# A change to a kernel

A Trainium2 kernel in Tile. Each change is traced through the code before it is run; then its result is given, and at the end why.

## The inputs

The reference program's inputs, by name, type and shape:

~~~text
x: float32 [16, 256, 256]
ctx_1024: float32 [16, 256, 256]
mask_BxS2_bk1: bool [16, 256]
L0_attn_A: float32 [64, 64]
L0_attn_Bm: float32 [256, 64]
L0_attn_W_imp: float32 [256, 64]
L0_attn_W_router: float32 [64, 256]
L0_attn_compress: float32 [64, 256, 128]
L0_attn_K: float32 [8192, 128]
L0_attn_V: float32 [8192, 256]
L0_xattn_Wq: float32 [256, 1024]
L0_xattn_Wkv: float32 [256, 2048]
L0_xattn_Wo: float32 [1024, 256]
L0_xattn_bo: float32 [256]
L0_ffn_controller: float32 [256, 32, 4]
L0_ffn_f1: float32 [256, 32, 4, 32]
L0_ffn_bias: float32 [32, 4, 32]
L0_ffn_f2: float32 [32, 4, 32, 256]
~~~

## The kernel

This version passes the check below.

~~~python
from contextlib import ExitStack
from functools import partial
import concourse.bass as bass
import concourse.tile as tile
from concourse import mybir
from concourse._compat import with_exitstack
F32 = mybir.dt.float32
FR = mybir.dt.float32r
BF = mybir.dt.bfloat16
U32 = mybir.dt.uint32
U8 = mybir.dt.uint8
AF = mybir.ActivationFunctionType
ALU = mybir.AluOpType
AX = mybir.AxisListType
PSUM = bass.MemoryType.PSUM
DRAM = bass.MemoryType.DRAM
B, S, D, T = 16, 256, 256, 4096
NT = T // 128
R, NC, NK, SD = 128, 64, 8192, 64
H, DH = 16, 64
NQ = 6
E5 = 148.4131591025766
EM5 = 0.006737946999085467
@with_exitstack
def decoder(ctx, tc, x, xT, cT, mT, A, AT, Bm, WiT, WrT, comp, KT, V, Wq, Wkv, Wo, bo,
            ctl, f1, fb, f2, ident, tie, bd4, out):
    nc = tc.nc
    vec, act, pool, pe, sp = nc.vector, nc.scalar, nc.gpsimd, nc.tensor, nc.sync
    def mm3(ps, lh, ll, rh, rl, start, stop):
        pe.matmul(ps, lh, rh, start=start, stop=False)
        pe.matmul(ps, lh, rl, start=False, stop=False)
        return pe.matmul(ps, ll, rh, start=False, stop=stop)
    cst = ctx.enter_context(tc.tile_pool(name="cst", bufs=1))
    dr = ctx.enter_context(tc.tile_pool(name="dr", bufs=1, space=DRAM))
    idt = cst.tile([128, 128], F32, name="idt")
    sp.dma_start(idt, ident)
    mhalf = cst.tile([128, 1], F32, name="mhalf")
    pool.memset(mhalf, -0.5)
    scd = dr.tile([128, 4096], F32, name="scd")
    wks = dr.tile([128, 2, 2, 2048], F32, name="wks")
    x1d = [dr.tile([256, D], F32, name=f"x1d{b}") for b in range(B)]
    x1td = [dr.tile([128, 2, S], F32, name=f"x1td{b}") for b in range(B)]
    khd = [dr.tile([2, 64, H, S], F32, name=f"khd{p}") for p in range(B // 2)]
    vsd = [dr.tile([512, 1024], F32, name=f"vsd{p}") for p in range(B // 2)]
    x2d = [dr.tile([256, D], F32, name=f"x2d{b}") for b in range(B)]
    pmd = [dr.tile([128, 256], F32, name=f"pmd{b}") for b in range(B)]
    qd = [dr.tile([4, 128, 512], F32, name=f"qd{b}") for b in range(NQ)]
    zd = [dr.tile([8, 256], F32, name=f"zd{m}") for m in range(2 * B)]
    def ln_stats(y, sm):
        st = sm.tile([128, 6], F32, name="ln_st", tag="ln_st")
        vec.bn_stats(st, y)
        mv = sm.tile([128, 2], F32, name="ln_mv", tag="ln_mv")
        vec.bn_aggr(mv, st)
        rs = sm.tile([128, 1], F32, name="ln_rs", tag="ln_rs")
        pool.tensor_scalar(rs, mv[:, 1:2], 1e-5, None, ALU.add)
        pool.tensor_tensor(rs, rs, mhalf, ALU.pow)
        return mv, rs
    def ln_apply(dst, y, st):
        vec.tensor_scalar(dst, y, st[0][:, 0:1], st[1], ALU.subtract, ALU.mult)
    def layernorm(dst, y, sm):
        ln_apply(dst, y, ln_stats(y, sm))
    def split(hdst, ldst, f):
        act.copy(hdst, f)
        pool.tensor_tensor(ldst, f, hdst, ALU.subtract)
    sc = cst.tile([128, 2, 128], F32, name="sc")
    xb = cst.tile([128, 2, 256], F32, name="xb")
    def load_xb(b):
        sp.dma_start(xb, xT[:, b * 256:(b + 1) * 256].rearrange("(c p) s -> p c s", p=128))
    def load_sc(b, src):
        v = src.rearrange("(q c b) (k r) -> c b q k r", c=2, b=B, r=128)
        return [sp.dma_start(sc[:, dc, :], v[dc, b]) for dc in range(2)][1]
    def routing(KTh, KTl):
        with ExitStack() as es:
            ent = lambda **k: es.enter_context(tc.tile_pool(**k))
            p1 = ent(name="p1", bufs=1)
            cp = ent(name="cmp", bufs=5)
            kp = ent(name="kst", bufs=2)
            ps_c = ent(name="ps_c", bufs=2, space=PSUM)
            ps_r = ent(name="ps_r", bufs=2, space=PSUM)
            ps_a = ent(name="ps_a", bufs=1, space=PSUM)
            ps_s = ent(name="ps_s", bufs=2, space=PSUM)
            bank = lambda p, tag: p.tile([128, 512], F32, name=tag, tag=tag)
            Tk = p1.tile([128, 2, 2, 64], F32, name="sq")
            for a in range(2):
                sp.dma_start(Tk[0:64, 0, a], A)
                sp.dma_start(Tk[0:64, 1, a], AT)
            for a in range(2):
                sp.dma_start(Tk[64:128, 0, a], A)
            bm = p1.tile([128, 2, 64], F32, name="bm")
            sp.dma_start(bm, Bm.rearrange("(c p) n -> p c n", p=128))
            wr = p1.tile([128, 2, 64], F32, name="wr")
            sp.dma_start(wr, WrT.rearrange("(c p) n -> p c n", p=128))
            xf = p1.tile([128, 8, 2, 512], F32, name="xf")
            xl = xf.rearrange("p g c t -> p (g c t)")
            for g in range(8):
                sp.dma_start(xf[:, g], xT[:, g * 512:(g + 1) * 512].rearrange("(c p) t -> p c t", p=128))
            wit = p1.tile([64, 256], F32, name="wit")
            sp.dma_start(wit, WiT)
            hpm = p1.tile([128, 2, 16, 32], F32, name="hpm")
            pool.memset(hpm, 0.0)
            w2 = p1.tile([128, 32], F32, name="w2")
            pool.memset(w2, 0.0)
            def load_comp(c, cf=None):
                if cf is None:
                    cf = cp.tile([128, 2048], F32, name="cf")
                sp.dma_start(cf, comp[:, c * 2048:(c + 1) * 2048])
                cfs.append(cf)
            cfs = []
            for c in range(5):
                load_comp(c)
            sq = [Tk]
            for k in range(7):
                t0 = sq[-1]
                ps = bank(ps_c, "chain")
                pe.matmul(ps[:, 0:128], t0[0:64, 1], t0[0:64, 0].rearrange("p a e -> p (a e)"), start=True, stop=True)
                pe.matmul(ps[:, 128:256], t0[0:64, 0], t0[0:64, 1].rearrange("p a e -> p (a e)"), start=True, stop=True)
                t1 = p1.tile([128, 2, 2, 64], F32, name=f"sq{k}")
                vec.tensor_copy(t1, ps[:, 0:256].rearrange("p (x a e) -> p x a e", x=2, a=2))
                sq.append(t1)
            sk = []
            for k in range(4):
                p, pp = sq[2 * k], sq[2 * k + 1]
                t = p1.tile([128, 2, 64], F32, name=f"sk{k}")
                ps = bank(ps_a, "hps")
                pe.matmul(ps[0:64, 0:64], pp[0:64, 1, 0], p[0:64, 0, 0], start=True, stop=True)
                act.copy(t[0:64, 0], ps[0:64, 0:64])
                act.copy(t[64:128, 0], pp[64:128, 0, 0])
                act.copy(t[0:64, 1], p[0:64, 0, 0])
                act.copy(t[64:128, 1], idt[64:128, 64:128])
                sk.append(t)
            u = p1.tile([128, 2048], F32, name="u0")
            for g in range(8):
                ps = bank(ps_s, "scp")
                for dc in range(2):
                    for a in range(2):
                        pe.matmul(ps[a * 64:(a + 1) * 64, 0:256], bm[:, dc, :], xf[:, g, dc, a::2],
                                  start=(dc == 0), stop=(dc == 1))
                (vec.tensor_copy if g % 2 else act.copy)(u[:, g * 256:(g + 1) * 256], ps[:, 0:256])
            hT = p1.tile([64, 16], F32, name="hT")
            last = {}
            u0 = u
            for k in range(4):
                n = 2048 >> (2 * k + 2)
                ps = bank(ps_a, "vps")
                v = u.rearrange("p (n f) -> p n f", f=4) if k < 3 else u.rearrange("p (n f) -> p n f", f=2)
                nh = 2 if k == 0 else 1
                for hf in range(nh):
                    m = slice(hf * n // nh, (hf + 1) * n // nh)
                    for l in range(2):
                        for a in range(2 if k < 3 else 1):
                            mm = pe.matmul(ps[a * 64:(a + 1) * 64, m] if k < 3 else ps[0:64, 0:16], sk[k][:, l, :],
                                      v[:, m, 2 * a + l] if k < 3 else v[:, :, l], start=(l == 0), stop=(l == 1))
                    last[k] = mm
                    if k < 3:
                        if hf == 0:
                            u = p1.tile([128, n], F32, name=f"u{k + 1}")
                            u1 = u if k == 0 else u1
                        vec.tensor_copy(u[:, m], ps[:, m])
                    else:
                        vec.tensor_copy(hT, ps[0:64, 0:16])
            er = p1.tile([128, NT, 64], F32, name="er")
            mx = p1.tile([128, NT], F32, name="mx")
            def prefer(g, after):
                rt = bank(ps_r, "rt")
                with tc.issue_after(after.ins):
                    for dc in range(2):
                        for a in range(2):
                            pe.matmul(rt[a * 64:(a + 1) * 64, :], wr[:, dc, :], xf[:, g * 2 + a, dc, :],
                                      start=(dc == 0), stop=(dc == 1))
                rs = p1.tile([128, 512], F32, name="rs", bufs=2)
                act.copy(rs, rt)
                rp = bank(ps_c, "chain")
                with tc.issue_after(after.ins):
                    for k in range(4):
                        pe.transpose(rp[:, k * 128:(k + 1) * 128], rs[:, k * 128:(k + 1) * 128], idt)
                rv = rp.rearrange("p (k a n) -> p a k n", a=2, n=64)
                m_ = mx[:, g * 8:g * 8 + 8].rearrange("p (a k) -> p a k", a=2)
                e_ = er[:, g * 8:g * 8 + 8, :].rearrange("p (a k) n -> p a k n", a=2)
                vec.tensor_reduce(m_, rv, AX.X, ALU.max)
                vec.tensor_tensor(e_, rv, m_.unsqueeze(3).broadcast_to([128, 2, 4, 64]), ALU.subtract)
                ex = act.activation(e_, e_, AF.Exp)
                vec.tensor_reduce(m_, e_, AX.X, ALU.add)
                return ex
            prefer(0, last[1])
            prefer(1, last[3])
            hpp = bank(ps_a, "hps")[:, 0:32].rearrange("p (c b) -> p c b", b=16)
            for dc in range(2):
                pe.matmul(hpp[:, dc, :], wit[:, dc * 128:(dc + 1) * 128], hT, start=True, stop=True)
            vec.tensor_copy(hpm.rearrange("p c (j i) q -> p c j (i q)", j=4)[:, :, :, 0:100:33],
                            hpp.rearrange("p c (j i) -> p c j i", i=4))
            ips = bank(ps_a, "vps")
            for i in range(4):
                for dc in range(2):
                    for j in range(4):
                        b = j * 4 + i
                        mm = pe.matmul(ips[j * 32:(j + 1) * 32, 0:256], hpm[:, dc, b, :], xf[:, b // 2, dc, (b % 2) * 256:(b % 2) * 256 + 256],
                                  start=(i == 0 and dc == 0), stop=(i == 3 and dc == 1), tile_position=(0, j * 32))
            nm = p1.tile([128, 1], F32, name="nm")
            vec.tensor_reduce(nm, ips[:, 0:256], AX.X, ALU.max)
            vec.tensor_scalar(nm, nm, -1.0, None, ALU.mult)
            il = u1[:, 0:256]
            ss = p1.tile([128, 1], F32, name="ss")
            act.activation(il, ips[:, 0:256], AF.Exp, bias=nm, accum_out=ss)
            load_comp(5, u0)
            prefer(2, mm)
            ex = prefer(3, mm)
            load_xb(0)
            load_comp(6, xl[:, 4096:6144])
            load_comp(7, xl[:, 6144:8192])
            for c in range(8):
                kf = kp.tile([128, 1024], F32, name="kf", bufs=3)
                sl = slice(c * 1024, c * 1024 + 1024)
                sp.dma_start(kf, KT[:, sl])
                with tc.issue_after(ex.ins):
                    act.copy(KTh[:, sl], kf)
                pool.tensor_tensor(KTl[:, sl], kf, KTh[:, sl], ALU.subtract)
            vec.reciprocal(mx, mx)
            tps = bank(ps_a, "hps")
            for hf in range(2):
                pe.transpose(tps[:, hf * 128:(hf + 1) * 128], il[:, hf * 128:(hf + 1) * 128], idt)
            vec.tensor_tensor(hpm.rearrange("p h (j i) q -> p h j (i q)", j=4)[:, :, :, 0:100:33],
                              tps[:, 0:256].rearrange("p (h j i) -> p h j i", h=2, j=4)[:, :, :, 0:4],
                              mx.rearrange("p (j i h) -> p h j i", h=2, i=4), ALU.mult)
            nps = bank(ps_a, "vps")
            for i in range(4):
                for hf in range(2):
                    for j in range(4):
                        b = j * 4 + i
                        pe.matmul(nps[j * 32:(j + 1) * 32, 0:64], hpm[:, hf, b, :], er[:, b * 2 + hf, :],
                                  start=(i == 0 and hf == 0), stop=(i == 3 and hf == 1), tile_position=(0, j * 32))
            nw = p1.tile([128, 2, 64], F32, name="nw")
            rn = p1.tile([128, 1], F32, name="rn")
            vec.tensor_reduce(rn, nps[:, 0:64], AX.X, ALU.add)
            vec.scalar_tensor_tensor(rn, ss, 1e-8, rn, ALU.mult, ALU.add)
            vec.reciprocal(rn, rn)
            vec.tensor_scalar(nw, nps[:, 0:64].unsqueeze(1).broadcast_to([128, 2, 64]), rn, None, ALU.mult)
            wps = bank(ps_a, "hps")
            pe.transpose(wps[:, 0:128], nw.rearrange("p a n -> p (a n)"), idt)
            for g in range(2):
                r = slice(g * 64, g * 64 + 64)
                vec.tensor_copy(w2[r, g * 16:g * 16 + 16].rearrange("n (j i) -> n j i", i=4),
                                wps[r, 0:128].rearrange("n (j q) -> n j q", j=4)[:, :, 0:4])
            for c in range(8):
                so = xl[:, c * 512:(c + 1) * 512]
                ps = bank(ps_s, "scp")
                for q in range(4):
                    pe.matmul(ps[q * 32:(q + 1) * 32, :], w2, cfs[c][:, q * 512:(q + 1) * 512], start=True, stop=True,
                              tile_position=(0, q * 32))
                if c % 2:
                    act.copy(so, ps)
                else:
                    vec.tensor_copy(so, ps)
                if c in (3, 7):
                    if c == 7:
                        load_sc(0, xl[:, 0:4096])
                    sl = slice(c * 512 - 1536, c * 512 + 512)
                    sp.dma_start(scd[:, sl], xl[:, sl])
    def layer_a(wqh, wql):
        with ExitStack() as es:
            ent = lambda **k: es.enter_context(tc.tile_pool(**k))
            kp = ent(name="a_k", bufs=1, side="right")
            KTh = kp.tile([128, NK], FR, name="KTh")
            KTl = kp.tile([128, NK], FR, name="KTl")
            routing(KTh, KTl)
            ssp = [ent(name=f"a_s{k}", bufs=1) for k in range(2)]
            wp = ent(name="a_w", bufs=2)
            gp = ent(name="a_g", bufs=12)
            tp = ent(name="a_t", bufs=1)
            sm = ent(name="a_sm", bufs=6)
            psS = ent(name="psS", bufs=2, space=PSUM)
            psP = ent(name="psP", bufs=2, space=PSUM)
            psQ = ent(name="psQ", bufs=1, space=PSUM)
            psT = ent(name="psT", bufs=1, space=PSUM)
            def evac(ps):
                f = tp.tile([128, 512], F32, name="sf", bufs=4)
                act.copy(f, ps)
                return f
            cts = [None]
            vw_ = {}
            def wkv_unit(c):
                f = tp.tile([128, 512], F32, name="sf", bufs=4)
                t = tp.tile([128, 2, 512], FR, name="st", bufs=1)
                dc, o = c // 4, (c % 4) * 512
                with tc.issue_after(scl[1].ins):
                    sp.dma_start(f, Wkv[dc * 128:(dc + 1) * 128, o:o + 512])
                with tc.issue_after(ev[0].ins):
                    split(t[:, 0, :], t[:, 1, :], f)
                sp.dma_start(wks[:, :, dc, o:o + 512], t.bitcast(F32))
            def wq_unit(c):
                f = tp.tile([128, 512], F32, name="sf", bufs=4)
                dc, o = c // 2, (c % 2) * 512
                sp.dma_start(f, Wq[dc * 128:(dc + 1) * 128, o:o + 512])
                split(wqh[:, dc, o:o + 512], wql[:, dc, o:o + 512], f)
            def load_pair(p):
                cth = tp.tile([128, 2, 512], FR, name="cth")
                ctl_ = tp.tile([128, 2, 512], FR, name="ctl")
                for dc in range(2):
                    f = tp.tile([128, 512], F32, name="sf", bufs=4)
                    sp.dma_start(f, cT[dc * 128:(dc + 1) * 128, p * 512:(p + 1) * 512])
                    split(cth[:, dc, :], ctl_[:, dc, :], f)
                cts[0] = cth, ctl_
            def k_unit(p, c):
                cth, ctl_ = cts[0]
                w = wp.tile([128, 2, 2, 128], FR, name="kw")
                sp.dma_start(w.bitcast(F32), wks[:, :, :, c * 128:(c + 1) * 128])
                ps = psP.tile([128, 512], F32, name="pj")
                for dc in range(2):
                    mm3(ps, w[:, 0, dc, :], w[:, 1, dc, :], cth[:, dc, :], ctl_[:, dc, :], dc == 0, dc == 1)
                f = evac(ps).rearrange("q (b s) -> q b s", b=2)
                for hp in range(2):
                    sp.dma_start(khd[p][:, :, 2 * c + hp, :].rearrange("b d s -> d b s"), f[hp * 64:(hp + 1) * 64])
            def v_unit(p, c, tt):
                cth, ctl_ = cts[0]
                if tt == 0:
                    vw_[c] = wp.tile([128, 2, 2, 256], FR, name="vw")
                    sp.dma_start(vw_[c].bitcast(F32), wks[:, :, :, 1024 + c * 256:1280 + c * 256])
                w = vw_[c]
                ps = psP.tile([128, 512], F32, name="pj")
                for k in range(2):
                    tk = slice(tt * 256 + k * 128, tt * 256 + k * 128 + 128)
                    for dc in range(2):
                        mm3(ps[:, k * 256:(k + 1) * 256], cth[:, dc, tk], ctl_[:, dc, tk],
                            w[:, 0, dc, :], w[:, 1, dc, :], dc == 0, dc == 1)
                f = evac(ps)
                sp.dma_start(vsd[p][tt * 256:(tt + 1) * 256, c * 256:(c + 1) * 256].rearrange("(k q) n -> q k n", q=128),
                             f.rearrange("q (k n) -> q k n", k=2))
            def make_q(b):
                if b:
                    load_xb(b)
                    scl[b] = load_sc(b, scd)
                ps = psQ.tile([128, 512], F32, name="pq")
                for dc in range(2):
                    pe.matmul(ps[:, 0:256], sc[:, dc, :], xb[:, dc, :], start=(dc == 0), stop=(dc == 1))
                qh = tp.tile([128, 256], FR, name="qh", bufs=2)
                ql = tp.tile([128, 256], FR, name="ql", bufs=2)
                qf = tp.tile([128, 256], F32, name="qf")
                act.copy(qf, ps[:, 0:256])
                split(qh, ql, qf)
                qs[b] = qh, ql
            sqr = 1.0 / (float(R) ** 0.5)
            qs, s_, g_, y_, scl, ev, sl_, x1T = {}, {}, {}, {}, {}, {}, {}, {}
            def score_chunk(n, c):
                qh, ql = qs[n // 2]
                tk = slice((n % 2) * 128, (n % 2) * 128 + 128)
                if c == 0:
                    s_[n] = ssp[n % 2].tile([128, NK], F32, name="s")
                ps = psS.tile([128, 1024], F32, name="ss")
                for k in range(2):
                    o = slice(c * 1024 + k * 512, c * 1024 + k * 512 + 512)
                    sl_[n, c] = mm3(ps[:, k * 512:(k + 1) * 512], qh[:, tk], ql[:, tk], KTh[:, o], KTl[:, o], True, True)
                ev[n] = act.copy(s_[n][:, c * 1024:(c + 1) * 1024], ps)
            def topk_max(n):
                s = s_[n]
                m8 = sm.tile([128, 8], F32, name="m8")
                vec.max(m8, s)
                w = sm.tile([128, 8], F32, name="w")
                nm = sm.tile([128, 1], F32, name="nm")
                act.mul(nm, m8[:, 0:1], -sqr)
                sw = sm.tile([128, 1], F32, name="sw")
                act.activation(w, m8, AF.Exp, bias=nm, scale=sqr, accum_out=sw)
                g_[n] = m8, w, sw
            def topk_index(n):
                m8, w, sw = g_[n]
                i8 = sm.tile([128, 8], U32, name="i8")
                vec.max_index(i8, m8, s_.pop(n))
                vec.reciprocal(sw, sw)
                act.activation(w, w, AF.Copy, scale=sw)
                gs = []
                for k in range(8):
                    g = gp.tile([128, D], F32, name="g")
                    pool.indirect_dma_start(out=g, out_offset=None, in_=V,
                                            in_offset=bass.IndirectOffsetOnAxis(ap=i8[:, k:k + 1], axis=0))
                    gs.append(g)
                g_[n] = gs, w
            def load_x(n):
                y_[n] = tp.tile([128, D], F32, name="y", bufs=3)
                sp.dma_start(y_[n], x[n * 128:n * 128 + 128, :])
            def combine(n):
                gs, w = g_.pop(n)
                y = y_[n]
                if n == N - 1:
                    for k in range(8):
                        vec.scalar_tensor_tensor(y, gs[k], w[:, k:k + 1], y, ALU.mult, ALU.add)
                else:
                    for k in range(8):
                        act.activation(gs[k], gs[k], AF.Copy, scale=w[:, k:k + 1])
                        if k:
                            pool.tensor_tensor(gs[0], gs[0], gs[k], ALU.add)
                    pool.tensor_tensor(y, y, gs[0], ALU.add)
                sq = gs[1]
                st = sm.tile([128, 4], F32, name="lst")
                act.activation(sq, y, AF.Copy, scale=-1.0 / D, accum_out=st[:, 0:1])
                act.activation(sq, y, AF.Square, bias=st[:, 0:1], accum_out=st[:, 1:2])
                pool.tensor_scalar(st[:, 1:2], st[:, 1:2], 1.0 / D, 1e-5, ALU.mult, ALU.add)
                pool.tensor_tensor(st[:, 1:2], st[:, 1:2], mhalf, ALU.pow)
                act.activation(st[:, 2:3], st[:, 0:1], AF.Copy, scale=st[:, 1:2])
                y_[n] = y, st
            def finish(n):
                b, tt = n // 2, n % 2
                tk = slice(tt * 128, tt * 128 + 128)
                y, st = y_.pop(n)
                act.activation(y, y, AF.Identity, scale=st[:, 1:2], bias=st[:, 2:3])
                sp.dma_start(x1d[b][tk, :], y)
                ps = psT.tile([128, 512], F32, name="pt")
                for dc in range(2):
                    pe.transpose(ps[:, dc * 128:(dc + 1) * 128], y[:, dc * 128:(dc + 1) * 128], idt)
                f = tp.tile([128, 2, 128], F32, name="x1f", bufs=1)
                act.copy(f, ps[:, 0:256].rearrange("p (c t) -> p c t", c=2))
                sp.dma_start(x1td[b][:, :, tk], f)
            def q_unit(b, g):
                if g == 0:
                    f = tp.tile([128, 512], F32, name="sf", bufs=4)
                    sp.dma_start(f, x1td[b].rearrange("p c t -> p (c t)"))
                    x1T[b] = [tp.tile([128, 2, 256], FR, name=f"x1T{l}", bufs=1) for l in range(2)]
                    split(*x1T[b], f.rearrange("p (c t) -> p c t", c=2))
                xh, xl = x1T[b]
                ps = psP.tile([128, 512], F32, name="pj")
                for c in range(2):
                    w = slice((2 * g + c) * 128, (2 * g + c) * 128 + 128)
                    for dc in range(2):
                        mm3(ps[:, c * 256:(c + 1) * 256], wqh[:, dc, w], wql[:, dc, w], xh[:, dc, :], xl[:, dc, :], dc == 0, dc == 1)
                sp.dma_start(qd[b][g], evac(ps))
            make_q(0)
            for c in range(8):
                score_chunk(0, c)
            make_q(1)
            N = 2 * B
            nq = [0]
            qpos = lambda n: () if n < 5 or n >= N or nq[0] >= 4 * NQ else (4,) if n >= 40 else (4,)
            for n in range(N + 2):
                fill = []
                if n < N:
                    topk_max(n)
                    if n == 0:
                        for c in range(8):
                            wkv_unit(c)
                    if 1 <= n < 5:
                        wq_unit(n - 1)
                    if n % 4 == 0:
                        load_pair(n // 4)
                    p, r = n // 4, n % 4
                    units = [partial(k_unit, p, c) for c in range(8)]
                    for c in range(4):
                        units[4 * c + 2:4 * c + 2] = [partial(v_unit, p, c, 0), partial(v_unit, p, c, 1)]
                    o = (0, 3, 7, 11, 16)
                    fill = units[o[r]:o[r + 1]]
                for c in range(8):
                    if n + 1 < N:
                        score_chunk(n + 1, c)
                    if fill and c in (1,2,3,5,7):
                        g = sl_.get((n + 1 - 0, c))
                        with tc.issue_after(g.ins) if g else ExitStack():
                            fill.pop(0)()
                    if c in qpos(n):
                        with tc.issue_after(sl_[n + 1, c].ins) if n + 1 < N else ExitStack():
                            q_unit(*divmod(nq[0], 4))
                        nq[0] += 1
                    if c == 5:
                        if 0 <= n - 2 < N:
                            finish(n - 2)
                        if 0 <= n - 1 < N:
                            load_x(n - 1)
                        if n < N:
                            topk_index(n)
                while fill:
                    fill.pop(0)()
                if 0 <= n - 1 < N:
                    combine(n - 1)
                if n % 2 == 1 and (n + 1) // 2 + 1 < B:
                    make_q((n + 1) // 2 + 1)
    def layer_b(wqh, wql):
        with ExitStack() as es:
            ent = lambda **k: es.enter_context(tc.tile_pool(**k))
            lp = ent(name="b_l", bufs=3, side="right")
            ep = ent(name="b_e", bufs=4, side="right")
            e1 = ent(name="b_e1", bufs=2)
            cb = ent(name="b_c", bufs=1)
            ez = ent(name="b_ez", bufs=7)
            up = ent(name="b_u", bufs=3)
            cw = ent(name="b_cw", bufs=1)
            op = ent(name="b_o", bufs=2)
            sm = ent(name="b_sm", bufs=2)
            psE = ent(name="psE", bufs=4, space=PSUM)
            psA = ent(name="psA", bufs=2, space=PSUM)
            psQ = ent(name="psQ", bufs=1, space=PSUM)
            psO = ent(name="psO", bufs=1, space=PSUM)
            mu = cb.tile([128, 2, 16], U8, name="mu")
            sp.dma_start(mu, mT.rearrange("(c p) b -> p c b", p=128))
            ub = cb.tile([128, 2, 16], F32, name="ub")
            vec.tensor_copy(ub, mu)
            vec.tensor_scalar(ub, ub, E5 - EM5, EM5, ALU.mult, ALU.add)
            vts = []
            for k in range(2):
                vts.append(cb.tile([128, 2, 512], F32, name=f"v{k}"))
            on = cb.tile([128, 2, 32], F32, name="on")
            pool.memset(on, 0.0)
            for r in range(2):
                pool.memset(on[:, r, r * 16:r * 16 + 16], 1.0)
            qk, uz_, o_, x1_, z_, x1T, es_ = {}, {}, {}, {}, {}, {}, {}
            def load_batch(b):
                xh = e1.tile([128, 2, 256], FR, name="x1Th")
                xl = e1.tile([128, 2, 256], FR, name="x1Tl")
                xf = e1.tile([128, 2, 256], F32, name="x1Tf", bufs=1)
                sp.dma_start(xf, x1td[b])
                split(xh, xl, xf)
                x1T[b] = xh, xl
            def load_x1(b):
                x1 = op.tile([128, 2, D], F32, name="x1", bufs=3)
                sp.dma_start(x1, x1d[b].rearrange("(c p) d -> p c d", p=128))
                pool.tensor_tensor(x1, x1, bob.unsqueeze(1).broadcast_to([128, 2, D]), ALU.add)
                x1_[b] = x1
            def load_quarter(i):
                b, g = i // 4, i % 4
                p, k = b // 2, b % 2
                if g == 0 and b >= NQ:
                    load_batch(b)
                hs = slice(g * 4, g * 4 + 4)
                rows = slice(0, 64), slice(64, 128)
                k1 = lp.tile([128, 4, 256], FR, name="k1")
                k2 = lp.tile([128, 2, 256], FR, name="k2")
                kf = lp.tile([128, 4, 256], F32, name="kf", bufs=2)
                kg = lp.tile([128, 2, 256], F32, name="kg", bufs=2)
                kh = lp.tile([128, 2, 256], FR, name="kh", bufs=1)
                for hp in range(2):
                    sp.dma_start(kf[rows[hp]], khd[p][k, :, hs, :])
                for hp in range(2):
                    sp.dma_start(kg[rows[hp]], khd[p][k, :, g * 4 + hp:g * 4 + 4:2, :])
                act.copy(k1, kf)
                split(kh, k2, kg)
                q1 = lp.tile([128, 2, 2, 256], FR, name="q1")
                if b < NQ:
                    ps = lp.tile([128, 512], F32, name="qf", bufs=2)
                    sp.dma_start(ps, qd[b][g])
                else:
                    xh, xl = x1T[b]
                    ps = psQ.tile([128, 512], F32, name="pq")
                    for c in range(2):
                        w = slice((2 * g + c) * 128, (2 * g + c) * 128 + 128)
                        for dc in range(2):
                            mm3(ps[:, c * 256:(c + 1) * 256], wqh[:, dc, w], wql[:, dc, w], xh[:, dc, :], xl[:, dc, :], dc == 0, dc == 1)
                pv = ps.rearrange("p (c s) -> p c s", c=2)
                for hp in range(2):
                    act.copy(q1[rows[hp], hp], pv[rows[hp]])
                for hp in range(2):
                    vec.tensor_tensor(q1[rows[1 - hp], hp], pv[rows[hp]], q1[rows[hp], hp], ALU.subtract)
                qk[i] = q1, k1, k2
            def load_v(m):
                b, g = m // 2, m % 2
                p, o = b // 2, (b % 2) * 256
                sp.dma_start(vts[m % 2], vsd[p][o:o + 256, g * 512:(g + 1) * 512].rearrange("(c j) n -> j c n", j=128))
            def scores(m, pr):
                b = m // 2
                q1, k1, k2 = qk[2 * m + pr // 2]
                pq = pr % 2
                e = ep.tile([128, 1024], F32, name="e")
                pss = [psE.tile([128, 2, 256], F32, name=f"sps{a}", bufs=2) for a in range(2)]
                for jc in range(2):
                    j = slice(jc * 128, jc * 128 + 128)
                    for hp in range(2):
                        pe.matmul(pss[hp][:, jc, :], k1[:, pq * 2 + hp, j], q1[:, hp, pq, :], start=True, stop=False)
                    for hp in range(2):
                        hs = slice(hp * 64, hp * 64 + 64)
                        pe.matmul(pss[hp][:, jc, :], k2[hs, pq, j], q1[hs, hp, pq, :], start=False, stop=True)
                for hp in range(2):
                    act.activation(e.rearrange("p (c a s) -> p a c s", c=2, a=2)[:, hp], pss[hp], AF.Exp, scale=DH ** -0.5)
                for jc in range(2):
                    w = e[:, jc * 512:(jc + 1) * 512]
                    vec.tensor_scalar(w, w, ub[:, jc, b:b + 1], EM5, ALU.min, ALU.max)
                es = ez.tile([128, 512], F32, name="es")
                pool.tensor_tensor(es, e[:, 0:512], e[:, 512:1024], ALU.add)
                return e, es
            def weigh(m, pr, e, es):
                v = vts[m % 2]
                if pr == 0:
                    uz_[m] = up.tile([128, 4, 256], F32, name="uz")
                    es_[m] = []
                es_[m].append(es)
                av = psA.tile([128, 512], F32, name="av")
                for jc in range(2):
                    for hp in range(2):
                        h = pr * 2 + hp
                        pe.matmul(av[hp * 64:(hp + 1) * 64, 0:256], v[:, jc, h * 64:(h + 1) * 64],
                                  e[:, jc * 512 + hp * 256:jc * 512 + hp * 256 + 256], start=(jc == 0), stop=(jc == 1))
                if pr == 3:
                    for r in range(2):
                        for q in range(4):
                            pe.matmul(av[q * 32:(q + 1) * 32, 256:512], on[:, r, :],
                                      es_[m][q % 2 * 2 + r][:, (q // 2) * 256:(q // 2) * 256 + 256],
                                      start=(r == 0), stop=(r == 1), tile_position=(0, q * 32))
                act.copy(uz_[m][:, pr, :], av[:, 0:256])
                if pr == 3:
                    es_.pop(m)
                    zr = up.tile([128, 256], F32, name="zr", bufs=2)
                    vec.reciprocal(zr, av[:, 256:512])
                    sp.dma_start(zd[m], zr[0:128:16, :])
                    z_[m] = op.tile([128, 4, 256], F32, name="rz", bufs=2)
                    for hp in range(2):
                        sp.dma_start(z_[m][hp * 64:hp * 64 + 64].rearrange("p a s -> p (a s)"),
                                     zd[m][hp * 4:hp * 4 + 4, :].rearrange("(o a) s -> o (a s)", o=1).broadcast_to([64, 1024]))
            def norm(m):
                oh = op.tile([128, 4, 256], FR, name="oh", bufs=3)
                ol = op.tile([128, 4, 256], FR, name="ol", bufs=3)
                of = op.tile([128, 4, 256], F32, name="of", bufs=1)
                vec.tensor_tensor(of, uz_.pop(m), z_.pop(m), ALU.mult)
                split(oh, ol, of)
                o_[m] = oh, ol
            tl_ = {}
            def tail(b, qt):
                x1 = x1_[b]
                halves = [o_[2 * b], o_[2 * b + 1]]
                if qt == 0:
                    tl_[b] = [op.tile([128, 2, 256], FR, name="x2Th", bufs=1), op.tile([128, 2, 256], FR, name="x2Tl", bufs=1)], []
                ts_ = slice(qt * 128, qt * 128 + 128)
                ps = psO.tile([128, 512], F32, name="po")
                for c in range(8):
                    oh, ol = halves[c // 4]
                    mm3(ps[:, 0:256], oh[:, c % 4, ts_], ol[:, c % 4, ts_], woh[:, c, :], wol[:, c, :], c == 0, c == 7)
                y = op.tile([128, D], F32, name="y")
                vec.tensor_tensor(y, ps[:, 0:256], x1[:, qt, :], ALU.add)
                layernorm(y, y, sm)
                tl_[b][1].append(y)
            def tail_t(b, qt):
                x2T, ys = tl_[b]
                y = ys[qt]
                ts_ = slice(qt * 128, qt * 128 + 128)
                sp.dma_start(x2d[b][ts_, :], y)
                pt = psO.tile([128, 512], F32, name="po")
                for dc in range(2):
                    pe.transpose(pt[:, dc * 128:(dc + 1) * 128], y[:, dc * 128:(dc + 1) * 128], idt)
                ptv = pt[:, 0:256].rearrange("p (c t) -> p c t", c=2)
                act.copy(x2T[0][:, :, ts_], ptv)
                vec.tensor_tensor(x2T[1][:, :, ts_], ptv, x2T[0][:, :, ts_], ALU.subtract)
            def tail_r(b):
                x2T, _ = tl_.pop(b)
                ps = psO.tile([128, 512], F32, name="po")
                for dc in range(2):
                    mm3(ps[:, 0:256], cth[:, dc, :], ctl_[:, dc, :], x2T[0][:, dc, :], x2T[1][:, dc, :], dc == 0, dc == 1)
                lg = op.tile([128, 8, 32], F32, name="lg", bufs=1)
                vec.tensor_tensor(lg, ps[:, 0:256].rearrange("p (g t) -> p g t", t=32),
                                  tieb.unsqueeze(1).broadcast_to([128, 8, 32]), ALU.add)
                gm = sm.tile([128, 8], F32, name="gm")
                vec.tensor_reduce(gm, lg, AX.X, ALU.max)
                vec.tensor_tensor(lg, lg, gm.unsqueeze(2).broadcast_to([128, 8, 32]), ALU.is_equal)
                sp.dma_start(pmd[b], lg.rearrange("p g t -> p (g t)"))
            M = 2 * B
            pend = []
            jobs = {}
            for m in range(M):
                jobs.setdefault(4 * m + 10, []).append(partial(norm, m))
            for b in range(B):
                for k, f in enumerate((partial(tail, b, 0), partial(tail, b, 1), partial(tail_t, b, 0), partial(tail_t, b, 1),
                                       partial(tail_r, b))):
                    jobs.setdefault(8 * b + 15 + k, []).append(f)
            for i in range(2):
                load_quarter(i)
            load_v(0)
            for i in range(4 * M + 20):
                m, pr = i // 4, i % 4
                if i == 3:
                    cth = cw.tile([128, 2, 128], FR, name="cth")
                    ctl_ = cw.tile([128, 2, 128], FR, name="ctl")
                    f = e1.tile([128, 1024], F32, name="e")
                    fv = f[:, 0:256].rearrange("p (c n) -> p c n", c=2)
                    sp.dma_start(fv, ctl.rearrange("(c p) n -> p c n", p=128))
                    act.copy(cth, fv)
                    vec.tensor_tensor(ctl_, fv, cth, ALU.subtract)
                    bob = cw.tile([128, D], F32, name="bob")
                    sp.dma_start(bob, bo.rearrange("(a d) -> a d", a=1).broadcast_to([128, D]))
                    tieb = cw.tile([128, 32], F32, name="tieb")
                    sp.dma_start(tieb, tie.rearrange("(a d) -> a d", a=1).broadcast_to([128, 32]))
                    woh = cw.tile([128, 8, 256], FR, name="woh")
                    wol = cw.tile([128, 8, 256], FR, name="wol")
                    for c in range(2):
                        f = e1.tile([128, 1024], F32, name="e")
                        fv = f.rearrange("p (c n) -> p c n", c=4)
                        sp.dma_start(fv, Wo[c * 512:(c + 1) * 512, :].rearrange("(c p) n -> p c n", p=128))
                        act.copy(woh[:, 4 * c:4 * c + 4, :], fv)
                        vec.tensor_tensor(wol[:, 4 * c:4 * c + 4, :], fv, woh[:, 4 * c:4 * c + 4, :], ALU.subtract)
                if i % 8 == 7 and i // 8 < B:
                    load_x1(i // 8)
                if i % 2 == 0 and i // 2 + 2 < 2 * M:
                    load_quarter(i // 2 + 2)
                if pr == 2 and m + 1 < M:
                    load_v(m + 1)
                if m < M:
                    pend.append((m, pr) + scores(m, pr))
                if len(pend) > 2 or (m >= M and pend):
                    weigh(*pend.pop(0))
                for j in jobs.pop(i, []):
                    j()
    def layer_f():
        with ExitStack() as es:
            ent = lambda **k: es.enter_context(tc.tile_pool(**k))
            dps = [ent(name=f"f_d{eh}", bufs=1, side="right") for eh in range(2)]
            pp = ent(name="f_p", bufs=1, side="right")
            wa = ent(name="f_a", bufs=3)
            wk = ent(name="f_w", bufs=4)
            sm = ent(name="f_sm", bufs=3)
            dd = ent(name="f_dd", bufs=1)
            psX = ent(name="psX", bufs=4, space=PSUM)
            psT = ent(name="psT", bufs=2, space=PSUM)
            psI = ent(name="psI", bufs=2, space=PSUM)
            m4 = wa.tile([128, 4], F32, name="m4", bufs=1)
            sp.dma_start(m4, bd4)
            fbt = wa.tile([128, 32], F32, name="fbt", bufs=1)
            sp.dma_start(fbt, fb)
            pm_, x2_, xs_, dsp_, dd_, w_, y_ = {}, {}, {}, {}, {}, {}, {}
            def load_x2(b):
                x2_[b] = wa.tile([128, 2, D], F32, name="x2")
                sp.dma_start(x2_[b], x2d[b].rearrange("(c p) d -> p c d", p=128))
            def disp(h, ehs, i):
                t = h * 16 + i
                b, c = t // 2, t % 2
                tk = slice(c * 128, c * 128 + 128)
                if i == 0:
                    for eh in ehs:
                        dsp_[h, eh] = dps[eh].tile([128, 2, 64, 64], F32, name="dsp")
                if c == 0:
                    if b not in pm_:
                        pm_[b] = pp.tile([128, 256], F32, name=f"pm{b}")
                        sp.dma_start(pm_[b], pmd[b])
                    load_x2(b)
                xs = wa.tile([128, 2, D], FR, name="xs")
                split(xs[:, 0], xs[:, 1], x2_[b][:, c])
                n = 64 * len(ehs)
                er = slice(ehs[0] * 64, ehs[0] * 64 + n)
                pt = psT.tile([128, 512], F32, name="pt")
                pe.transpose(pt[:, 0:n], pm_[b][er, tk], idt[er, er])
                bdt = wa.tile([128, 4, 128], FR, name="bdt", bufs=2)
                bd_ = bdt.rearrange("p g e -> p (g e)")[:, 0:4 * n].rearrange("p (g e) -> p g e", g=4)
                vec.tensor_tensor(bd_, pt[:, 0:n].unsqueeze(1).broadcast_to([128, 4, n]),
                                  m4.unsqueeze(2).broadcast_to([128, 4, n]), ALU.mult)
                if len(ehs) == 1:
                    ps = psX.tile([128, 2, 256], F32, name="px")
                    pss = [ps[:, dc] for dc in range(2)]
                else:
                    pss = [psX.tile([128, 512], F32, name="px") for dc in range(2)]
                for dc in range(2):
                    for hl in range(2):
                        pe.matmul(pss[dc], xs[:, hl, dc * 128:(dc + 1) * 128], bd_.rearrange("p g e -> p (g e)"),
                                  start=(hl == 0), stop=(hl == 1))
                if len(ehs) == 1:
                    src = ps.rearrange("p c (g e) -> p c e g", g=4)
                    dst = dsp_[h, ehs[0]][:, :, :, i * 4:i * 4 + 4]
                    if i % 2:
                        vec.tensor_copy(dst, src)
                    else:
                        act.copy(dst, src)
                else:
                    for dc in range(2):
                        for eh in range(2):
                            src = pss[dc].rearrange("p (g e) -> p e g", g=4)[:, eh * 64:eh * 64 + 64]
                            dst = dsp_[h, eh][:, dc, :, i * 4:i * 4 + 4]
                            if dc and i % 4:
                                vec.tensor_copy(dst, src)
                            else:
                                act.copy(dst, src)
            def load_w(h, k2):
                f1t = wk.tile([128, 2, 256], F32, name="f1t")
                sp.dma_start(f1t, f1[:, k2 * 256:(k2 + 1) * 256].rearrange("(c p) n -> p c n", p=128))
                f2t = wk.tile([128, 2, D], F32, name="f2t")
                sp.dma_start(f2t, f2[k2 * 256:(k2 + 1) * 256, :].rearrange("(c p) n -> p c n", p=128))
                w_[h, k2] = f1t, f2t
            def ffn(h, k2):
                eh = k2 // 8
                dsp = dsp_[h, eh]
                if k2 == 0:
                    dd_[h] = dd.tile([128, 64, D], F32, name="dd")
                f1t, f2t = w_.pop((h, k2))
                ps = psI.tile([128, 2, 64], F32, name="pi", padded_shape=[128, 2, 256])
                for c in range(2):
                    for e in range(4):
                        o = c * 128 + e * 32
                        for dc in range(2):
                            pe.matmul(ps[e * 32:(e + 1) * 32, c, :], f1t[:, dc, o:o + 32],
                                      dsp[:, dc, (k2 % 8) * 8 + c * 4 + e, :], start=(dc == 0), stop=(dc == 1),
                                      tile_position=(0, e * 32))
                inn = wk.tile([128, 2, 64], F32, name="inn", bufs=2)
                bd = wk.tile([128, 2, 2, 4, 32], F32, name="bd", bufs=2)
                for c in range(2):
                    act.activation(inn[:, c], ps[:, c, :], AF.Relu, bias=fbt[:, k2 * 2 + c:k2 * 2 + c + 1])
                    vec.tensor_tensor(bd[:, c], inn[:, c].rearrange("p (g a) -> p a g", a=2).unsqueeze(2).broadcast_to([128, 2, 4, 32]),
                                      m4.unsqueeze(1).unsqueeze(3).broadcast_to([128, 2, 4, 32]), ALU.mult)
                it = wk.tile([128, 2, 2, D], F32, name="it", bufs=3)
                for c in range(2):
                    pq = psX.tile([128, 512], F32, name="px")
                    for gh in range(2):
                        pe.matmul(pq[:, gh * 256:(gh + 1) * 256], bd[:, c, gh].rearrange("p e g -> p (e g)"), f2t[:, c, :],
                                  start=True, stop=True)
                    src = pq.rearrange("p (a d) -> p a d", a=2)
                    if c:
                        act.copy(it[:, c], src)
                    else:
                        vec.tensor_copy(it[:, c], src)
                    kb = k2 * 2 + c
                    sp.dma_start(dd_[h][kb * 4:kb * 4 + 4], it[:, c])
            def combine(h, j):
                b = h * 8 + j
                load_x2(b)
                y = wk.tile([128, 2, D], F32, name="y", bufs=3)
                ps = psT.tile([128, 512], F32, name="pt")
                for c in range(2):
                    for g in range(4):
                        o = c * 128 + g * 32
                        pe.matmul(ps[g * 32:(g + 1) * 32, c * 256:c * 256 + 256], pm_[b][:, o:o + 32],
                                  dd_[h][:, j * 8 + c * 4 + g, :], start=True, stop=True, tile_position=(0, g * 32))
                vec.tensor_tensor(y, ps.rearrange("p (c d) -> p c d", c=2), x2_[b], ALU.add)
                mv = sm.tile([128, 2, 2], F32, name="f_mv")
                for c in range(2):
                    st = sm.tile([128, 6], F32, name="f_st")
                    vec.bn_stats(st, y[:, c])
                    vec.bn_aggr(mv[:, c], st)
                rs = sm.tile([128, 2, 2], F32, name="f_rs")
                pool.tensor_scalar(rs[:, :, 0], mv[:, :, 1], 1e-5, None, ALU.add)
                pool.tensor_tensor(rs[:, :, 0], rs[:, :, 0], mhalf.broadcast_to([128, 2]), ALU.pow)
                pool.tensor_tensor(rs[:, :, 1], mv[:, :, 0], rs[:, :, 0], ALU.mult)
                pool.tensor_scalar(rs[:, :, 1], rs[:, :, 1], -1.0, None, ALU.mult)
                y_[b] = y, rs
            def store(h, j):
                b = h * 8 + j
                y, rs = y_.pop(b)
                for c in range(2):
                    act.activation(y[:, c], y[:, c], AF.Identity, scale=rs[:, c, 0:1], bias=rs[:, c, 1:2])
                sp.dma_start(out[b * 256:(b + 1) * 256, :].rearrange("(c p) d -> p c d", p=128), y)
            def comb(h, f=None):
                for j in range(9):
                    if j < 8:
                        combine(h, j)
                    if j:
                        store(h, j - 1)
                    if f:
                        f(j)
            ws = [(h, k) for h in range(2) for k in range(16)]
            nw = 0
            def run(h, k):
                nonlocal nw
                while nw < min(len(ws), h * 16 + k + 4):
                    load_w(*ws[nw])
                    nw += 1
                ffn(h, k)
            for i in range(16):
                disp(0, (0, 1), i)
            for k in range(8):
                run(0, k)
            for k in range(8, 16):
                run(0, k)
                disp(1, (0,), k - 8)
            comb(0, lambda j: disp(1, (0,), 8 + j) if j < 8 else None)
            for k in range(8):
                run(1, k)
                disp(1, (1,), 2 * k)
                disp(1, (1,), 2 * k + 1)
            for k in range(8, 16):
                run(1, k)
            comb(1)
    with tc.tile_pool(name="wq", bufs=1, side="right") as qp:
        wqh = qp.tile([128, 2, 1024], FR, name="wqh")
        wql = qp.tile([128, 2, 1024], FR, name="wql")
        layer_a(wqh, wql)
        layer_b(wqh, wql)
    layer_f()
def kernel(x, ctx_1024, mask_BxS2_bk1, L0_attn_A, L0_attn_Bm, L0_attn_W_imp, L0_attn_W_router, L0_attn_compress,
           L0_attn_K, L0_attn_V, L0_xattn_Wq, L0_xattn_Wkv, L0_xattn_Wo, L0_xattn_bo, L0_ffn_controller,
           L0_ffn_f1, L0_ffn_bias, L0_ffn_f2):
    import numpy as np
    import concourse.bacc as bacc
    from concourse.bass_utils import run_bass_kernel_spmd
    a = lambda v: np.asarray(v)
    x2 = a(x).reshape(T, D)
    host = {
        "x": x2,
        "xT": x2.T,
        "cT": a(ctx_1024).reshape(T, D).T,
        "mT": a(mask_BxS2_bk1).T,
        "A": a(L0_attn_A),
        "AT": a(L0_attn_A).T,
        "Bm": a(L0_attn_Bm),
        "WiT": a(L0_attn_W_imp).T,
        "WrT": a(L0_attn_W_router).T,
        "comp": a(L0_attn_compress).reshape(NC, 2, 4, 8, 512).transpose(1, 0, 3, 2, 4).reshape(128, 128 * 128),
        "KT": a(L0_attn_K).T,
        "V": a(L0_attn_V),
        "Wq": a(L0_xattn_Wq),
        "Wkv": a(L0_xattn_Wkv),
        "Wo": a(L0_xattn_Wo),
        "bo": a(L0_xattn_bo),
        "ctl": a(L0_ffn_controller).reshape(D, 128),
        "f1": a(L0_ffn_f1).reshape(D, 4096),
        "fb": a(L0_ffn_bias).reshape(32, 128).T,
        "f2": a(L0_ffn_f2).reshape(4096, D),
        "ident": np.eye(128, dtype=np.float32),
        "tie": np.linspace(0.0, 1e-06, 32, dtype=np.float32),
        "bd4": np.repeat(np.eye(4, dtype=np.float32), 32, axis=0),
    }
    nc = bacc.Bacc("TRN2", target_bir_lowering=False, num_devices=1)
    arrays, args = {}, []
    for name, v in host.items():
        v = np.ascontiguousarray(v)
        arrays[f"in_{name}_dram"] = v
        args.append(nc.dram_tensor(f"in_{name}_dram", v.shape, mybir.dt.from_np(v.dtype), kind="ExternalInput").ap())
    args.append(nc.dram_tensor("out_0_dram", (T, D), F32, kind="ExternalOutput").ap())
    with tile.TileContext(nc, schedule_with_timeline_sim=True) as tc:
        decoder(tc, *args)
    r = run_bass_kernel_spmd(nc, [arrays], core_ids=[0])
    return r.results[0]["out_0_dram"].reshape(B, S, D)
~~~

## The check

Each version is built for the chip and then run in the instruction-level simulator with its race detector on. The run must end, and the outputs must be finite and agree with the reference within bounds. A version can fail by a data race, a semaphore race, a deadlock, NaN or inf, wrong values, a read of memory that it has not written, or a refusal by the build. The simulator fills memory that was never written with NaN and refuses most reads of bytes that still belong to an earlier tile. Tile gives a tile its slot at its first write; tiles of one tag take their slots in the order in which the code first writes them, while other ready work may be reordered; a deadlock over slots is found when the kernel is built. The race detector takes semaphore waits and drains, with what follows from them, as order. Queue order serves between TensorE's matmuls and transposes, except in the row-tile case below; on another engine it does not order a compute instruction's write after an earlier compute instruction's read, whatever the distance. It also counts as data races, when nothing orders them, two engines on one PSUM bank and 32-partition quadrant, reads included; two matmuls from different row tiles of one tiling mode into one bank and quadrant; and two Pool instructions in which different Q7 cores both read or both write the same 16 partitions, the cores being counted from each operand's start partition. A wait on an engine's compute instruction covers its earlier compute instructions. Most reads of SBUF or PSUM bytes last written under another tensor's name are refused, padding included.

## Change 1, to the kernel above

~~~diff
--- before.py
+++ after.py
@@ -426,7 +426,7 @@
             make_q(1)
             N = 2 * B
             nq = [0]
-            qpos = lambda n: () if n < 5 or n >= N or nq[0] >= 4 * NQ else (4,) if n >= 40 else (4,)
+            qpos = lambda n: () if n < 5 or n >= N or nq[0] >= 4 * NQ else ((2,6),(6,),(6,),())[n % 4]
             for n in range(N + 2):
                 fill = []
                 if n < N:
~~~

### Trace

1. The diff has one hunk, in `layer_a`. `qpos` now returns `((2,6),(6,),(6,),())[n % 4]` where it returned `(4,)` for every live `n`. It moves calls of `q_unit`, which touch PSUM tag `pj` (psP, 2 slots), SBUF tags `sf` (4 slots), `x1T0`/`x1T1` (1 slot each), DRAM `x1td[b]` and `qd[b][g]`, the counter `nq`, and the keys `sl_[n + 1, c]`. No tile, shape or pool is altered.

2. Does every unit still get issued? The guard gives `()` for `n < 5`.
   - First trips: n=5 (5%4=1) runs unit 0 at c=6; n=6 runs unit 1 at c=6; n=7 runs none; n=8 runs unit 2 at c=2 and unit 3 at c=6; n=9 runs unit 4.
   - Four units fall in each group of four trips, so b=0 takes n=5,6,8,8.
   - Middle: b=3 takes n=17,18,20,20. Last: b=5 takes n=25,26,28,28.
   - `qpos(n)` is evaluated again for each c. At n=28, c=6 the counter is 23, below `4 * NQ` = 24, so unit 23 runs and `nq` becomes 24. From n=29 on the result is `()`.

   All of `qd[0..5][0..3]` is written, which covers layer_b's `if b < NQ` reads.

3. Does `x1td[b]` exist when `q_unit(b, 0)` loads it? `finish(n - 2)` runs at c=5, so `finish(2b + 1)` is traced in trip 2b+3. `q_unit(b, 0)` is traced in trip 4b+5 at c=6. For b=0 that is 3 against 5, for b=3 it is 9 against 17, and for b=5 it is 13 against 25. Both column halves `x1td[b][:, :, tk]` are therefore traced earlier, and the DRAM tile gives the load a tracked read-after-write dependency. The read is of written bytes under the same name.

4. Is the key in `tc.issue_after(sl_[n + 1, c].ins)` present? Inside the same c, `score_chunk(n + 1, c)` runs first under `n + 1 < N` and sets `sl_[n, c]` for that chunk. For n=8 the keys are (9,2) and (9,6); for n=28 they are (29,2) and (29,6). The added edges start at an earlier TensorE matmul, so they point forward in code order.

5. Do two units in one trip, or a fill beside a unit, jam `pj` or `sf`? At n=8 the fills `units[0:3]` pop at c=1,2,3. At c=2 the order is score chunk, fill, `q_unit`. Each fill takes one `pj` and is drained by `evac` into one `sf`, which its DMA then reads; none of these tiles stays held into a later call. `q_unit` with g=2 takes one `pj` and one `sf`. At c=6 no fill pops, as 6 is absent from `(1,2,3,5,7)`. For n%4 of 1 or 2 the four fills are spent by c=5. Every holder's last reader precedes the next allocation that needs its slot, so no cycle forms in these tags.

6. `x1T0`/`x1T1` have one slot. The tiles of b are last read by `q_unit(b, 3)` at trip 4b+8, and those of b+1 are first written at trip 4b+9, traced later. At g=2 and g=3, now in the same trip, both read the live `x1T[b]`. The single slot suffices.

7. At c=6 the units come after `topk_index(n)`. Its eight `g` tiles meet `bufs=12` while eight of n-1 may still be held until `combine(n - 1)` after the c loop. Could the moved unit stand between that wait and its release? `combine(n - 1)` needs `g`, `y`, `w`, `lst` and `mhalf`, none produced by `q_unit`. `q_unit` in turn needs `x1td`, `wqh`, `wql` and its own tags, nothing from `topk_index(n)`. The late four gathers wait only for `combine`, and ready work can be reordered around them, so the move adds no edge to that wait.

8. New neighbours on engines: the `split` subtraction on Pool at n=9, c=6 sits near gathers and `combine` adds. Its operands start at partition 0 with 128 partitions, so each core keeps its own 16. The ScalarE `evac` reads a psP bank; psS, psQ and psT hold other banks (4+2+1+1=8). Two engines on a psP bank meet through the same `pj` tile, where Tile inserts the matmul-to-copy wait, or through a later `pj` tile in the same slot, whose first write waits for the earlier tile's last use. The PSUM page of the Trainium skill makes a bank × quadrant overlap between engines an error, and these waits close it.

9. Do `wqh`/`wql` precede use? `wq_unit(n - 1)` runs for n=1 to 4, before n=5. Values are unchanged, since each unit computes the same products.

10. Weighing: counts, sources and slots all close. The riskiest new access is the c=6 load of `x1td[b]`, closed by `finish(n - 2)` at trip 2b+3. A slot deadlock through changed scheduling order is the small remainder. The forecast is a pass.

Verdict before the run: it passes the check (chance of passing: 95 in 100).

### Result

The version passed the check.

## Why change 1 passed

A near version produced NaN or inf:

~~~text
NonfiniteError: qd4_150 has 65536 nan elements, 100%
~~~

From that version to this one:

~~~diff
--- before.py
+++ after.py
@@ -427,5 +427,5 @@
             N = 2 * B
             nq = [0]
-            qpos = lambda n: () if n < 8 or n >= N or nq[0] >= 4 * NQ else ((2,6),(),(6,),())[n % 4]
+            qpos = lambda n: () if n < 5 or n >= N or nq[0] >= 4 * NQ else ((2,6),(6,),(6,),())[n % 4]
             for n in range(N + 2):
                 fill = []
~~~

The change could most easily have broken on the number of units issued. Layer_b reads `qd[b][g]` for every `b < NQ`, so 24 calls of `q_unit` must occur before n reaches `N` = 32. The line `((2,6),(6,),(6,),())[n % 4]` gives 2+1+1+0 = 4 calls per four trips. Starting at n=5, they end with unit 23 at n=28, c=6.

The near version's table `((2,6),(),(6,),())` gives only 3 per four trips, starting at n=8. Trips 8 to 31 form six groups, hence 18 calls, units 0 to 17. Unit 17 is `qd[4][1]`, so `qd[4][2]`, `qd[4][3]` and all of `qd[5]` stay unwritten.

The message fits: a quarter has 128 × 512 = 65536 elements, all NaN in `qd4_150`. The read is likely the load `sp.dma_start(ps, qd[b][g])` at b=4, g=2. The rule is the check's own: unwritten memory is filled with NaN.

Placement holds too: `finish(2b + 1)` is traced in trip 2b+3, and `q_unit(b, 0)` not before trip 4b+5. The single-slot `x1T` tiles of b are last read in trip 4b+8, before their successors' first write in trip 4b+9.

On a chip. No chip run of this version is shown, and a pass in the simulator leaves that open.

The trace in hindsight. The forecast was right. Step 2 decided it: counting the calls to 24 by n=28 is exactly the count the near version lacks, 18 by n=31. Recounted, b=3 takes trips 17, 18, 20, 20 and b=5 takes 25, 26, 28, 28. Step 10 ranks the `x1td[b]` load as riskiest, while the near version's run points to the count closed in step 2. Step 7 leans on the check's statement that "other ready work may be reordered"; the order that the scheduler chose is not printed. The pass settles the slot-deadlock remainder that step 10 left open, for the build and simulator.

To carry over. When a change redistributes work units over loop trips by a modulo table with a start guard, sum the calls up to the last live trip and compare them with the slices a later phase reads unconditionally.
